# A change to a kernel

A Trainium2 kernel in raw Bass. Each change is traced through the code before it is run; then its result is given, and at the end why.

## The inputs

From the reference program:

~~~python
kernel_name = 'mk_decoder_preln_d4_seqx_r4_42b31f'
~~~

The reference program's inputs, by name, type and shape:

~~~text
x: float32 [8, 256, 256]
ctx_1024: float32 [8, 256, 256]
L0_attn_Wq: float32 [16, 16]
L0_attn_Wk: float32 [16, 16]
L0_attn_Wv: float32 [16, 16]
L0_xattn_Wq: float32 [256, 256]
L0_xattn_bq: float32 [256]
L0_xattn_Wk: float32 [256, 256]
L0_xattn_bk: float32 [256]
L0_xattn_Wv: float32 [256, 256]
L0_xattn_bv: float32 [256]
L0_xattn_Wo: float32 [256, 256]
L0_xattn_bo: float32 [256]
L0_ffn_w_router: float32 [8, 256]
L0_ffn_w_gate: float32 [8, 704, 256]
L0_ffn_w_up: float32 [8, 704, 256]
L0_ffn_w_down: float32 [8, 256, 704]
L1_attn_decay_logit: float32 [256]
L1_attn_W: float32 [256, 256]
L1_attn_b: float32 [256]
L1_attn_conv_w: float32 [256, 1, 5]
L1_attn_conv_b: float32 [256]
L1_xattn_Wq: float32 [16, 256, 16]
L1_xattn_Wk: float32 [16, 256, 16]
L1_xattn_Wv: float32 [16, 256, 16]
L1_xattn_Wo: float32 [256, 256]
L1_xattn_bo: float32 [256]
L1_ffn_w_router: float32 [256]
L1_ffn_W_qkv: float32 [768, 256]
L1_ffn_W_out: float32 [256, 256]
L1_ffn_g1: float32 [256]
L1_ffn_g2: float32 [256]
L1_ffn_W1: float32 [682, 256]
L1_ffn_W2: float32 [682, 256]
L1_ffn_W3: float32 [256, 682]
L2_attn_w_fc: float32 [256, 256]
L2_attn_w_proj: float32 [256, 256]
L2_attn_ln_g: float32 [256]
L2_attn_ln_b: float32 [256]
L2_xattn_wq: float32 [256, 1024]
L2_xattn_wk: float32 [256, 1024]
L2_xattn_wv: float32 [256, 1024]
L2_xattn_wo: float32 [1024, 256]
L2_xattn_bo: float32 [256]
L2_xattn_w1: float32 [256, 1024]
L2_xattn_b1: float32 [1024]
L2_xattn_w2: float32 [1024, 256]
L2_xattn_b2: float32 [256]
L2_xattn_ln1_g: float32 [256]
L2_xattn_ln1_b: float32 [256]
L2_xattn_ln2_g: float32 [256]
L2_xattn_ln2_b: float32 [256]
L2_ffn_Wg: float32 [8, 256]
L2_ffn_W1: float32 [8, 256, 1024]
L2_ffn_b1: float32 [8, 1024]
L2_ffn_W2: float32 [8, 1024, 256]
L2_ffn_b2: float32 [8, 256]
L3_attn_W_attn: float32 [256, 768]
L3_attn_b_attn: float32 [768]
L3_attn_W_proj: float32 [256, 256]
L3_attn_b_proj: float32 [256]
L3_attn_rel_pos_emb: float32 [16, 256, 16]
L3_xattn_weight: float32 [256, 128]
L3_xattn_kp_w: float32 [256, 256]
L3_xattn_kp_b: float32 [256]
L3_ffn_k0: bool [512, 1024]
L3_ffn_k1: bool [1024, 1024]
L3_ffn_k2: bool [1024, 256]
L3_ffn_s0: float32 []
L3_ffn_s1: float32 []
L3_ffn_s2: float32 []
~~~

## The kernel

This version passes the check below. Parts that the changes do not touch are left out, as marked.

~~~python
import itertools
from contextlib import ExitStack
import numpy as np
import concourse.bass as bass
from concourse import mybir
F32 = mybir.dt.float32
BF16 = mybir.dt.bfloat16
U8 = mybir.dt.uint8
I32 = mybir.dt.int32
U32 = mybir.dt.uint32
ALU = mybir.AluOpType
ACT = mybir.ActivationFunctionType
AX_X = mybir.AxisListType.X
P = 128
B, T, D = 8, 256, 256
TILES = B * T // P
DC = D // P
GROUPS = 4
# ... lines 19 to 21 left out
SLAB = 4096
ARENA = 9 * SLAB - 1024
# ... lines 24 to 30 left out
        self.k, self.name, self.engine, self.unit = k, name, engine, unit
        self.sem = k.ctx.enter_context(k.nc.semaphore(name))
        self.reserved = self.raised = 0
    def reserve(self, n):
        events = Events(self, self.reserved, n)
        self.reserved += n
        return events
class Events:
    def __init__(self, signal, base, n):
        self.counter, self.base, self.n = signal, base, n
# ... lines 41 to 43 left out
    def up(self):
        s = self.counter
        assert self.base <= s.raised < self.base + self.n, (s.name, s.raised, self.base, self.n)
        s.raised += 1
        s.k.last[s.engine] = (self, s.raised - self.base)
        return s.sem
# ... lines 50 to 52 left out
    def wait_ge(self, events, i=None):
        value = events.value(events.n if i is None else i)
        if value > self.seen.get(events.counter.name, 0):
            self.eng.wait_ge(events.counter.sem, value)
            self.seen[events.counter.name] = value
# ... lines 58 to 62 left out
class Uses:
    def __init__(self, k, first=0, count=8):
        self.k, self.first, self.count, self.at = k, first, count, 0
        self.table, self.counts = [], {"dve": 0, "act": 0, "sums": 0}
    def add(self, engine, banks=1, at=None):
        if at is None:
            if self.at % self.count + banks > self.count:
                self.at += self.count - self.at % self.count
            at = self.first + self.at % self.count
            self.at += banks
        self.counts[engine] += 1
        self.table.append((at, banks, engine, self.counts[engine]))
        return len(self.table) - 1
    def close(self):
        self.fill = self.k.counter("psum_filled", "pe").reserve(len(self.table))
        self.empty = {e: self.k.counter("emptied_by_" + e, e).reserve(self.counts[e]) for e in ("dve", "act")}
        self.empty["sums"] = self.k.counter("sums_divided", "dve").reserve(self.counts["sums"])
        return self
    def bank(self, u):
        at, banks = self.table[u][0:2]
        return self.k.psum[:, 512 * at:512 * (at + banks)]
    def take(self, u):
        at, banks = self.table[u][0:2]
        for j in range(at, at + banks):
            if self.k.emptied[j]:
                self.k.pe.wait_ge(*self.k.emptied[j])
            self.k.emptied[j] = self.emptied(u)
        return self.bank(u)
    def fills(self, u):
        assert self.fill.counter.raised == self.fill.base + u, (u, self.fill.counter.raised - self.fill.base)
        return self.fill.up()
    def filled(self, u):
        return self.fill, u + 1
    def empties(self, u):
        e, n = self.table[u][2:]
        assert self.empty[e].counter.raised == self.empty[e].base + n - 1, (u, e, n)
        return self.empty[e].up()
# ... lines 100 to 102 left out
    def by(self, u, engine):
        return self.table[u][2] == engine
class Core:
    def __init__(self, nc, d, ctx):
        self.nc, self.d, self.ctx = nc, d, ctx
        self.signals, self.last, self.emptied = {}, {}, [None] * 8
        self.pe, self.dve, self.act, self.pool, self.sp = (
            Queue(eng, self.counter(name + "_step", name)) for name, eng in
            (("pe", nc.tensor), ("dve", nc.vector), ("act", nc.scalar), ("pool", nc.gpsimd), ("sp", nc.sync)))
# ... lines 112 to 116 left out
        self.zT = sb("zT", [P, DC, TILES * P])
        arena = sb("arena", [P, ARENA])
        self.arena = arena[:, :]
# ... lines 120 to 150 left out
    def counter(self, name, engine, unit=1):
        if name not in self.signals:
            self.signals[name] = Signal(self, name, engine, unit)
        return self.signals[name]
    def loads(self, name, n):
        return self.counter(name, "dma", 16).reserve(n)
# ... lines 157 to 159 left out
        for mark in marks:
# ... lines 161 to 167 left out
def copied(k, engine, out, in_, scale=None, bias=None):
    nc = k.nc
    if engine == "act":
        if scale is None and bias is None:
            return nc.scalar.copy(out, in_)
        return nc.scalar.activation(out, in_, ACT.Identity, bias=0.0 if bias is None else bias,
                                    scale=1.0 if scale is None else scale)
    if scale is None and bias is None:
        return nc.vector.tensor_copy(out, in_)
    if bias is None:
        return nc.vector.tensor_scalar(out, in_, scale, None, ALU.mult)
    if scale is None:
        return nc.vector.tensor_scalar(out, in_, bias, None, ALU.add)
    return nc.vector.tensor_scalar(out, in_, scale, bias, ALU.mult, ALU.add)
# ... lines 182 to 201 left out
        k, nc, at = self.k, self.k.nc, slice(4 * g, 4 * g + 4)
# ... lines 203 to 208 left out
class Norm:
# ... lines 210 to 215 left out
        self.turned = k.counter("z_turned", "pe").reserve(DC * groups)
        self.zT = [k.counter("zT_by_" + e, e).reserve(groups) for e in ("dve", "act")]
# ... lines 218 to 222 left out
        self.done = {"z": 0, "z_act": 0, "twice": 0, "pe": GROUPS - groups, "dve": GROUPS - groups, "act": GROUPS - groups}
    def next(self, what, last):
        n = self.done[what]
        self.done[what] = max(n, last + 1)
# ... lines 227 to 233 left out
        for mark in x_in:
# ... lines 235 to 238 left out
    def dve_z(self, last):
# ... lines 240 to 243 left out
    def act_z(self, last):
# ... lines 245 to 250 left out
    def dve_zT(self, last):
# ... lines 252 to 254 left out
    def copy_turned(self, g, c):
        k = self.k
        q, engine = ((k.dve, "dve"), (k.act, "act"))[c]
        if self.gain:
            q.wait_ge(self.gain_in)
        q.wait_ge(self.turned, DC * g + c + 1)
        copied(k, engine, k.zT[:, c, 512 * g:512 * g + 512], k.psum[:, 512 * (6 + c):512 * (7 + c)],
               self.gain[0][:, c:c + 1] if self.gain else None,
               self.gain[1][:, c:c + 1] if self.gain else None).then_inc(self.zT[c].up(), 1)
    def pool_final(self, g):
        k, nc, at = self.k, self.k.nc, slice(4 * g, 4 * g + 4)
# ... lines 266 to 278 left out
    def act_twice(self, last):
        k = self.k
        self.act_z(last)
        if self.gain:
            for g in self.next("twice", last):
                if g >= 2:
                    self.act_zT(g - 2)
                    k.act.wait_ge(self.turned, DC * (g - 1))
# ... lines 287 to 293 left out
    def act_zT(self, last):
# ... lines 295 to 299 left out
    def pe_zT(self, last):
        k, nc = self.k, self.k.nc
        for g in self.next("pe", last):
# ... lines 303 to 307 left out
            for c in range(DC):
# ... lines 309 to 315 left out
                t.then_inc(self.turned.up(), 1)
# ... lines 317 to 321 left out
class StoreResult:
    def __init__(self, k):
        self.k, self.stored = k, k.loads("out_stored", GROUPS)
# ... lines 325 to 329 left out
    def sp_final(self, g, *x_in):
        k = self.k
        for mark in x_in:
            k.sp.wait_ge(*mark)
        k.nc.sync.dma_start(k.d["out"].rearrange("(i p) c -> p i c", p=P)[:, 4 * g:4 * g + 4, :],
                            k.x[:, 4 * g:4 * g + 4, :]).then_inc(self.stored.up(), 16)
        if g == GROUPS - 1:
            k.sp.wait_ge(self.stored)
class Bias:
    def __init__(self, k, norm, row):
        self.k, self.norm, self.row = k, norm, row
# ... lines 341 to 343 left out
        for mark in row_in + tuple(self.norm.z_in(TILES - 1)):
# ... lines 345 to 348 left out
class Product:
    def __init__(self, k, uses, norm, srcT, w, bias):
        self.k, self.uses, self.norm, self.srcT, self.w, self.bias = k, uses, norm, srcT, w, bias
        self.pairs = [uses.add("dve") for _ in range(TILES // 2)]
    def x_in(self, g):
        return self.uses.emptied(self.pairs[2 * g + 1])
    def pe(self, ready):
        k, nc, chunks = self.k, self.k.nc, self.w.shape[1]
        for n, u in enumerate(self.pairs):
            for mark in ready(2 * n):
                k.pe.wait_ge(*mark)
            bank = self.uses.take(u)
            for j in range(2):
                i = 2 * n + j
                pairs = [(self.srcT[:, c, P * i:P * i + P], self.w[:, c, :]) for c in range(chunks)]
                mm = products(nc, bank[:, D * j:D * j + D], pairs)
            mm.then_inc(self.uses.fills(u), 1)
            if n % 2:
                self.norm.pe_final(n // 2)
# ... lines 368 to 383 left out
class Features:
    def __init__(self, k, uses, dst, wT, src, groups=GROUPS, bias=None):
        self.k, self.uses, self.dst, self.wT, self.src, self.groups, self.bias = k, uses, dst, wT, src, groups, bias
        self.use = []
        for _ in range(groups):
            self.add(("dve", "act"))
    def add(self, engines):
        self.use.append([self.uses.add(engines[m % 2]) for m in range(DC)])
    def done(self, g):
        return [self.uses.emptied(u) for u in self.use[g]]
    def pe(self, g, ready):
        k = self.k
        for mark in ready:
            k.pe.wait_ge(*mark)
        for m, u in enumerate(self.use[g]):
            products(k.nc, self.uses.take(u), [(self.wT[:, c, P * m:P * m + P], self.src[:, c, 512 * g:512 * g + 512])
                                               for c in range(self.src.shape[1])]).then_inc(self.uses.fills(u), 1)
    def empty(self, g, engine):
        k = self.k
        q = k.dve if engine == "dve" else k.act
        for m, u in enumerate(self.use[g]):
            if self.uses.by(u, engine):
                q.wait_ge(*self.uses.filled(u))
                copied(k, engine, self.dst[:, m, 512 * g:512 * g + 512], self.uses.bank(u),
                       bias=None if self.bias is None else self.bias[:, m:m + 1]).then_inc(self.uses.empties(u), 1)
# ... lines 409 to 412 left out
class Turn:
    def __init__(self, k, uses, src, dst, tiles, scale=None, bias=None):
        self.k, self.uses, self.src, self.dst, self.scale, self.bias = k, uses, src, dst, scale, bias
        self.use = []
        for _ in range(tiles // 4):
            self.add()
    def add(self):
        self.use.append([self.uses.add(("dve", "act")[c]) for c in range(DC)])
    def done(self, g):
        return [self.uses.emptied(u) for u in self.use[g]]
    def pe(self, g, *ready):
        k = self.k
        for mark in ready:
            k.pe.wait_ge(*mark)
        for c, u in enumerate(self.use[g]):
            bank = self.uses.take(u)
            for j in range(4):
                t = k.nc.tensor.transpose(bank[:, P * j:P * j + P], self.src[:, 4 * g + j, P * c:P * c + P], k.ident)
            t.then_inc(self.uses.fills(u), 1)
    def empty(self, g, engine, c):
        k = self.k
        q, u = (k.dve if engine == "dve" else k.act), self.use[g][c]
        q.wait_ge(*self.uses.filled(u))
        copied(k, engine, self.dst[:, c, 512 * g:512 * g + 512], self.uses.bank(u),
               None if self.scale is None else self.scale[:, c:c + 1],
               None if self.bias is None else self.bias[:, c:c + 1]).then_inc(self.uses.empties(u), 1)
# ... lines 439 to 466 left out
        for mark in ready(b):
            k.pe.wait_ge(*mark)
        bank = use.take(u)
# ... lines 470 to 475 left out
        for mark in ready(b):
            k.pe.wait_ge(*mark)
        bank = use.take(u)
# ... lines 479 to 482 left out
def spectra_out(k, engine, use, uses, dst, halves):
    q = k.dve if engine == "dve" else k.act
    for b, u in uses:
        if use.by(u, engine):
            q.wait_ge(*use.filled(u))
            copied(k, engine, dst[:, :, b, :], use.bank(u).rearrange("p (a n) -> p a n", a=halves)).then_inc(use.empties(u), 1)
class L0Context:
    def __init__(self, k, uses):
        self.k, self.uses, slab, d = k, uses, k.slab, k.d
# ... lines 492 to 505 left out
class L0Attention(Stage):
# ... lines 507 to 514 left out
        self.norm = Norm(k)
# ... lines 516 to 535 left out
        k, nc, pe, use = self.k, self.k.nc, self.k.pe, self.uses
# ... lines 537 to 568 left out
        k, act, use, context = self.k, self.k.act, self.uses, self.context
# ... lines 570 to 579 left out
    def dve(self):
        k, nc, dve, use = self.k, self.k.nc, self.k.dve, self.uses
# ... lines 582 to 592 left out
        for mark in self.norm.zT_in(GROUPS - 1):
            dve.wait_ge(*mark)
        nc.vector.reduce_sum(self.sumT.rearrange("p (c b) -> p c b", c=DC),
                             k.zT[:, :, :].rearrange("p c (b t) -> p c b t", b=B), AX_X).then_inc(self.summed.up(), 1)
# ... lines 597 to 627 left out
class L0Autocorrelation(Stage):
# ... lines 629 to 636 left out
        self.bq, self.bk, self.bv = (self.rows[:, D * n:D * n + D] for n in range(3))
        self.bo = slab[6][:, 2816:3072]
# ... lines 639 to 652 left out
        self.norm = Norm(k, turned=False)
        self.bias = Bias(k, self.norm, self.bo)
# ... lines 655 to 672 left out
        k, nc, pe, use = self.k, self.k.nc, self.k.pe, self.uses
# ... lines 674 to 681 left out
        bank, w = use.take(self.w_turn), k.small[:, 384 + 3 * T:384 + 4 * T]
# ... lines 683 to 686 left out
        bank = use.take(self.w_spec)
# ... lines 688 to 700 left out
        self.product.norm = self.next.norm
        self.product.pe(lambda i: [use.emptied(self.out[2 * (i // 4) + 1])])
    def act(self):
        k, nc, act, use = self.k, self.k.nc, self.k.act, self.uses
# ... lines 705 to 710 left out
        nc.scalar.activation(w, corr, ACT.Exp, bias=neg, scale=1.0 / HD).then_inc(self.exps.up(), 1)
# ... lines 712 to 729 left out
        nc, dve, at = self.k.nc, self.k.dve, slice(1024 * n, 1024 * n + 1024)
# ... lines 731 to 743 left out
    def dve(self):
        k, nc, dve, use = self.k, self.k.nc, self.k.dve, self.uses
# ... lines 746 to 751 left out
        cols = k.slab[6][:, 3200:3328]
# ... lines 753 to 770 left out
        for u, dst in ((self.w_turn, self.wT), (self.w_spec, self.wf)):
            dve.wait_ge(*use.filled(u))
            nc.vector.tensor_copy(dst, use.bank(u)[:, 0:256].rearrange("p (a r) -> p a r", a=2)).then_inc(use.empties(u), 1)
# ... lines 774 to 792 left out
        k, nc, pool, use = self.k, self.k.nc, self.k.pool, self.uses
# ... lines 794 to 814 left out
class Router:
    def __init__(self, k, uses, norm, fetched, tiles, capacity, renormalise):
        self.k, self.uses, self.norm, self.fetched = k, uses, norm, fetched
# ... lines 818 to 843 left out
    def pe(self):
        k, nc, pe, use = self.k, self.k.nc, self.k.pe, self.uses
        pe.wait_ge(self.fetched)
        bank = use.take(self.use_logits)
        for i in range(TILES):
            self.norm.pe_zT(i // 4)
            for mark in self.norm.zT_in(i // 4):
                pe.wait_ge(*mark)
            mm = products(nc, bank[:, E * i:E * i + E], [(k.zT[:, c, P * i:P * i + P], self.wr[:, c, :]) for c in range(DC)])
        mm.then_inc(use.fills(self.use_logits), 1)
        pe.wait_ge(self.chosen)
        bank, flat = use.take(self.use_counts), self.hot.rearrange("p k i e -> p (k i e)")
        nc.tensor.matmul(bank[:, 0:256], k.earlier, flat, start=True, stop=True)
        nc.tensor.matmul(bank[:, 256:512], k.all_ones, flat, start=True, stop=True).then_inc(use.fills(self.use_counts), 1)
        bank, N = use.take(self.use_rows), 2 * TILES
        for c in range(N):
            pe.wait_ge(self.one_hot, c // 8 + 1)
            mm = nc.tensor.matmul(bank[:, 0:2 * self.tiles], self.low[:, c, :], self.parts[:, c, :],
                                  start=(c == 0), stop=(c == N - 1))
        mm.then_inc(use.fills(self.use_rows), 1)
# ... lines 864 to 877 left out
        k, nc, dve, use = self.k, self.k.nc, self.k.dve, self.uses
# ... lines 879 to 888 left out
        per_tile, before, place = (scratch[:, 768 + 256 * n:1024 + 256 * n] for n in range(3))
        by_expert, bank = "p (e n) -> p e n", use.bank(self.use_counts)
# ... lines 891 to 936 left out
    def invert(self):
        k, nc, dve, use, tiles, N = self.k, self.k.nc, self.k.dve, self.uses, self.tiles, 2 * TILES
# ... lines 939 to 951 left out
        number, second, empty = (k.slab[8][:, 2624 + 48 * n:2624 + 48 * n + tiles] for n in range(3))
        bank = use.bank(self.use_rows)
# ... lines 954 to 961 left out
        nc.vector.tensor_tensor(self.choice, empty, number, ALU.add).then_inc(self.routed.up(), 1)
# ... lines 963 to 981 left out
class Mixture(Stage):
    def rows_shared(self, per, blocks, ring=2):
# ... lines 984 to 990 left out
        self.per = per
# ... lines 992 to 1014 left out
    def sp_combine(self, dram):
        k = self.k
        rows = dram.rearrange("(r i p) c -> p r i c", p=P, r=2)
        for stored in self.y_stored:
            k.sp.wait_ge(stored)
# ... lines 1020 to 1049 left out
        cols = self.cols = k.d["L0_ffn_w"].shape[2]
        I = self.I = next(n for n in range(cols) if 2 * DC * n + tiles_of(n) * D == cols)
# ... lines 1052 to 1055 left out
        self.up = [w[:, DC * I:2 * DC * I].rearrange("p (c i) -> p c i", c=DC) for w in self.wbuf]
        self.down = [w[:, 2 * DC * I:cols].rearrange("p (m n) -> p m n", m=MT) for w in self.wbuf]
        at = cols * self.RING
# ... lines 1059 to 1070 left out
        self.norm = Norm(k)
# ... lines 1072 to 1090 left out
        at = min(P * m, self.I - P)
        return slice(at, at + P)
    def pe_turn(self, j):
        k, nc, use = self.k, self.k.nc, self.uses
# ... lines 1095 to 1101 left out
        bank, at = self.uses.take(self.gu[j][n]), self.half * n
# ... lines 1103 to 1107 left out
        k, nc, use = self.k, self.k.nc, self.uses
# ... lines 1109 to 1116 left out
        k, nc, use = self.k, self.k.nc, self.uses
        for u in self.hid_use[j]:
            k.pe.wait_ge(*use.emptied(u))
        bank = use.take(self.y_use[j])
        products(nc, bank[:, 0:D], [(self.hidT[j % 2][:, m, :], self.down[j % self.RING][:, m, :]) for m in range(self.MT)]).then_inc(use.fills(self.y_use[j]), 1)
    def pe(self):
        pe, use = self.k.pe, self.uses
        self.router.pe()
        self.pe_turn(0)
        for j in range(BLOCKS + 1):
            if j < BLOCKS:
                pe.wait_ge(self.ring[j % self.RING], j // self.RING + 1)
                pe.wait_ge(*use.emptied(self.turn[j]))
                self.pe_half(j, 0)
            if j:
                self.pe_hidden(j - 1)
            if j < BLOCKS:
                self.pe_half(j, 1)
                self.pe_turn(j + 1)
            if j:
                self.pe_out(j - 1)
        self.finals("pe")
# ... lines 1139 to 1232 left out
class L1Context:
# ... lines 1234 to 1248 left out
    def done(self):
        return self.keys.done(GROUPS - 1) + self.pairs.done()
    def pool(self):
        self.k.nc.gpsimd.memset(self.values, 0.0).then_inc(self.cleared.up(), 1)
# ... lines 1253 to 1279 left out
    def pe(self):
        k, nc, pe, use = self.k, self.k.nc, self.k.pe, self.uses
        pe.wait_ge(self.fetch.loaded)
        self.norm.pe_zT(GROUPS - 1)
        for g in range(GROUPS):
            self.context.keys.pe(g, [(self.context.fetch.loaded,)])
        for n, u in enumerate(self.out):
            self.context.pairs.pe_pair(n)
            pe.wait_ge(self.state_in, n // 2 + 1)
            pe.wait_ge(self.conv_in, n // 2 + 1)
            if n >= TILES // 4:
                pe.wait_ge(self.pool_conv_in, n // 2 - GROUPS // 2 + 1)
            bank = use.take(u)
            for j in range(2):
                i, out = 2 * n + j, bank[:, D * j:D * j + D]
                for c in range(DC):
                    nc.tensor.matmul(out, self.state[:, c, P * i:P * i + P], self.w[:, c, :], start=(c == 0), stop=(c == DC - 1))
                for c in range(DC):
                    mm = nc.tensor.matmul(out[:, P * c:P * c + P], self.conv[:, c, P * i:P * i + P], k.ident,
                                          start=False, stop=True, skip_group_check=True)
            mm.then_inc(use.fills(u), 1)
            if n % 2:
                self.next.norm.pe_final(n // 2)
# ... lines 1303 to 1381 left out
class PairValues:
# ... lines 1383 to 1387 left out
    def add(self, engine):
        self.use.append(self.uses.add(engine))
    def done(self):
        return [self.uses.emptied(u) for u in self.use[-2:]]
    def pe(self, ready):
        for n in range(len(self.use)):
            for mark in ready(2 * n):
                self.k.pe.wait_ge(*mark)
            self.pe_pair(n)
    def pe_pair(self, n):
        k, u = self.k, self.use[n]
        bank = self.uses.take(u)
        for j in range(2):
            i = 2 * n + j
            pairs = [(self.src[:, c, P * i:P * i + P], self.w[:, c, :]) for c in range(DC)]
            mm = products(k.nc, bank[:, D * j:D * j + D], pairs)
        mm.then_inc(self.uses.fills(u), 1)
    def empty(self, engine, cleared):
        for n in range(len(self.use)):
            self.empty_pair(n, engine, cleared)
    def empty_pair(self, n, engine, cleared):
        k, u = self.k, self.use[n]
        q = k.dve if engine == "dve" else k.act
        if self.uses.by(u, engine):
            q.wait_ge(*cleared)
            q.wait_ge(*self.uses.filled(u))
            copied(k, engine, self.dst[:, 16 * n:16 * n + 16, 0:3:2, :],
                   self.uses.bank(u).rearrange("p (x n e) -> p x n e", n=2, e=HD)).then_inc(self.uses.empties(u), 1)
class Queries:
# ... lines 1417 to 1421 left out
    def add(self):
        self.use.append([self.uses.add(("dve", "act")[m % 2]) for m in range(DC)])
    def done(self, g):
        return [self.uses.emptied(u) for u in self.use[g]]
    def pe(self, g, ready):
        k = self.k
        for mark in ready:
            k.pe.wait_ge(*mark)
        for m, u in enumerate(self.use[g]):
            products(k.nc, self.uses.take(u), [(self.wT[:, c, P * m:P * m + P], self.src[:, c, 512 * g:512 * g + 512])
                                               for c in range(self.src.shape[1])]).then_inc(self.uses.fills(u), 1)
    def empty(self, g, engine):
        k = self.k
        q, m = (k.dve, 0) if engine == "dve" else (k.act, 1)
        u = self.use[g][m]
        q.wait_ge(*self.uses.filled(u))
        for p in range(2):
            last = copied(k, engine, self.dst[p][:, m, 512 * g:512 * g + 512], self.uses.bank(u), k.head_scale[:, p:p + 1],
                          None if self.bias is None else self.bias[:, 2 * p + m:2 * p + m + 1])
        last.then_inc(self.uses.empties(u), 1)
class Attention:
# ... lines 1443 to 1471 left out
    def done(self, n):
        return self.uses.emptied(self.at_sum[n])
# ... lines 1474 to 1477 left out
    def heads(self, h):
        n, t, keys, chunks = self.groups[h // 2]
# ... lines 1480 to 1484 left out
    def minus_top(self, h):
        per = 4 * len(self.groups[h // 2][3])
        return self.k.small[:, 1024 + 8 * (h % 4):1024 + 8 * (h % 4) + per]
    def pe_score(self, h):
        k, nc, use = self.k, self.k.nc, self.uses
        n, t, keys, chunks = self.groups[h // 2]
# ... lines 1491 to 1496 left out
        for head, s, p, c, at in self.heads(h):
            strip = slice(32 * s, 32 * s + 32)
# ... lines 1499 to 1515 left out
    def pe_total(self, g):
        k, nc, use = self.k, self.k.nc, self.uses
        n, t, keys, chunks = self.groups[g]
# ... lines 1519 to 1522 left out
        for c in chunks:
            for p in range(2):
                for a, kt in enumerate(keys):
                    for s in range(4):
                        turned, at = at_of[c, p, s]
# ... lines 1528 to 1536 left out
    def pe(self, before, between={}):
        for mark in before:
            self.k.pe.wait_ge(*mark)
        U = self.units
        for h in range(U + 4):
            if h in between:
                between[h]()
            if h < U:
                self.pe_score(h)
            if 2 <= h < U + 2:
                self.pe_turn(h - 2)
            if self.total_at(h) is not None:
                self.pe_total(self.total_at(h))
    def act_exp(self, h):
        k, nc, act, use = self.k, self.k.nc, self.k.act, self.uses
        n, t, keys, chunks = self.groups[h // 2]
# ... lines 1553 to 1588 left out
    def dve_turned(self, h):
# ... lines 1590 to 1592 left out
        for s, u in enumerate(self.at_turn[h]):
# ... lines 1594 to 1596 left out
            nc.vector.tensor_copy(self.turned[h % 4][:, 512 * s:512 * s + 512], use.bank(u)).then_inc(use.empties(u), 1)
        if h % 2 and self.last_of(g):
# ... lines 1599 to 1601 left out
            if n >= 2:
                dve.wait_ge(*self.done(n - 2))
# ... lines 1604 to 1624 left out
class L1Attention(Stage):
    def __init__(self, k):
# ... lines 1627 to 1634 left out
        scores, turned = ([s[n][:, 1024 * m:1024 * m + 1024] for m in range(4)] for n in (2, 3))
# ... lines 1636 to 1639 left out
    def pe(self):
        self.k.pe.wait_ge(self.fetch.loaded)
        for g in range(GROUPS):
            self.norm.pe_zT(g)
            self.queries.pe(g, self.norm.zT_in(g))
        self.attention.pe(self.before)
        self.product.norm = self.next.norm
        self.product.pe(lambda i: [self.attention.done(i // 4 * 4 + 3)])
# ... lines 1648 to 1662 left out
    def sp(self):
        self.k.sp.wait_ge(*self.attention.done(TILES - 1))
        self.next.fetch.sp()
class L1MixtureOfDepths(Stage):
    EPS = 1e-6
    def __init__(self, k):
# ... lines 1669 to 1720 left out
        scores, turned = ([a[:, 0:1024], a[:, 1024:2048], b[:, 0:1024], b[:, 1024:2048]] for a, b in
# ... lines 1722 to 1769 left out
    def pe_out(self, n):
        k, use, u = self.k, self.uses, self.out_use[n]
        k.pe.wait_ge(*self.attention.done(2 * n + 1))
# ... lines 1773 to 1983 left out
    def pool(self):
        k, nc, pool = self.k, self.k.nc, self.k.pool
        for n in range(6):
            nc.gpsimd.memset(self.values[:, 512 * n:512 * n + 512], 0.0).then_inc(self.cleared.up(), 1)
# ... lines 1988 to 1999 left out
class L2Attention(Stage):
# ... lines 2001 to 2030 left out
    def pe_score(self, v):
# ... lines 2032 to 2036 left out
        for j in range(self.MT // 2):
            m, us = self.MT // 2 * half + j, self.score_use[v][2 * j:2 * j + 2]
            banks = [use.take(u) for u in us]
# ... lines 2040 to 2064 left out
    def pe(self):
        self.k.pe.wait_ge(self.fetch.loaded)
        for v in range(len(self.units) + 1):
            if v < len(self.units):
                self.pe_score(v)
            if v:
                self.pe_total(v - 1)
# ... lines 2072 to 2122 left out
class L2Cosine(Stage):
    HEAD = 64
    def __init__(self, k):
# ... lines 2126 to 2160 left out
        def context():
            for _ in range(2):
                self.k_use.append(u.add("dve", 2))
                self.v_use.append(u.add("act", 2))
        def queries():
            self.q_use.extend(u.add("dve", 2) for _ in range(2))
        context()
        queries()
        self.again = Turn(k, u, k.z, k.zT, 0, scale=g2, bias=b2n)
        for b in range(B):
            self.kv_use.append([u.add("dve") for _ in range(MT // 4)])
            self.qT_use.append([u.add("act") for _ in range(MT // 2)])
            if b + 1 < B:
                context()
            self.oT_use.append([u.add("act") for _ in range(MT // 2)])
            if b + 1 < B:
                queries()
# ... lines 2178 to 2181 left out
        for g in range(GROUPS + 1):
            if g < GROUPS:
                if g == 1:
                    self.again.add()
                self.h_use.append([u.add("act") for _ in range(MT)])
            if g:
                self.out_use.append([u.add("dve") for _ in range(2)])
        u.close()
        self.ctx_normed = k.counter("ctx_normed", "dve").reserve(TILES)
        self.mlp_loaded = k.loads("mlp_weights_loaded", 2)
# ... lines 2192 to 2210 left out
    def pe_queries(self, b):
        for i in (2 * b, 2 * b + 1):
            self.pe_rows(self.q_use[i], self.wq, self.k.zT, i)
    def pe(self):
# ... lines 2215 to 2220 left out
        for mark in self.ctx_turn.done(GROUPS - 1) + self.norm.zT_in(GROUPS - 1):
# ... lines 2222 to 2265 left out
        for g in range(GROUPS + 1):
            if g < GROUPS:
                if g == 1:
                    self.again.pe(GROUPS - 1, (self.renormed, GROUPS))
                for mark in self.again.done(g):
                    pe.wait_ge(*mark)
                for m, u in enumerate(self.h_use[g]):
                    products(nc, use.take(u), [(self.w1[:, c, P * m:P * m + P], k.zT[:, c, 512 * g:512 * g + 512])
# ... lines 2274 to 2304 left out
    def act(self):
# ... lines 2306 to 2310 left out
        self.norm.act_zT(GROUPS - 1)
        for mark in self.ctx_turn.done(GROUPS - 1) + self.norm.zT_in(GROUPS - 1):
# ... lines 2313 to 2349 left out
    def dve_unit(self, r, dst, u, free):
# ... lines 2351 to 2359 left out
        nc.vector.tensor_tensor(dst.rearrange("p (h e) -> p h e", h=H), heads,
# ... lines 2361 to 2375 left out
    def dve(self):
# ... lines 2377 to 2388 left out
        self.norm.dve_zT(GROUPS - 1)
        for mark in self.ctx_turn.done(GROUPS - 1) + self.norm.zT_in(GROUPS - 1):
# ... lines 2391 to 2436 left out
    def pool(self):
# ... lines 2438 to 2445 left out
        self.pool_bias(k.z, self.bo, 0, self.z_biased)
        for b in range(B):
# ... lines 2448 to 2450 left out
            if b < GROUPS - 1:
                self.pool_bias(k.z, self.bo, b + 1, self.z_biased)
# ... lines 2453 to 2468 left out
class L2Mixture(Mixture):
    def __init__(self, k):
# ... lines 2471 to 2480 left out
        hid = k.arena[:, 4 * SLAB:4 * SLAB + 2 * 4352]
        self.hid = [hid[:, 4352 * n:4352 * n + MT * CAPACITY].rearrange("p (m t) -> p m t", m=MT) for n in range(2)]
        self.b1_flat, self.b1 = k.small[:, 0:E * MT], k.small[:, 0:E * MT].rearrange("p (e m) -> p e m", e=E)
        self.b2_flat = k.arena[:, 4 * SLAB + 2 * 4352:4 * SLAB + 2 * 4352 + E * D]
# ... lines 2485 to 2489 left out
        tail = k.arena[:, 4 * SLAB + 2 * 4352 + E * D:4 * SLAB + 2 * 4352 + E * D + 2 * D + 32]
# ... lines 2491 to 2493 left out
        for e in range(E):
            self.h_use.append([[u.add("act") for _ in range(MT)] for _ in range(2)])
# ... lines 2496 to 2498 left out
            self.y_use.append([u.add("dve") for _ in range(RT)])
        u.close()
        self.biases_in = k.loads("expert_biases", 2)
        self.ring = [k.loads(f"expert_weights{n}", E) for n in range(2)]
# ... lines 2503 to 2516 left out
    def empty_turn(self, e, engine):
        k, use = self.k, self.uses
        q, c = (k.dve, 0) if engine == "dve" else (k.act, 1)
        if e < E:
# ... lines 2521 to 2524 left out
            copied(k, engine, self.rowsT[e % 2][:, c, :], use.bank(u)[:, 0:CAPACITY]).then_inc(use.empties(u), 1)
    def pe(self):
# ... lines 2527 to 2529 left out
        for e in range(E):
# ... lines 2531 to 2534 left out
            for half in range(2):
                span = slice(self.half * half, self.half * half + self.half)
# ... lines 2537 to 2551 left out
    def pe_strips(self, e):
        nc, use, u, per = self.k.nc, self.uses, self.strip_use[e], self.MT // 4
        bank = use.take(u)
        for j in range(per):
            for s in range(4):
                mm = nc.tensor.matmul(bank[32 * s:32 * s + 32, 0:D], self.hid[e % 2][:, per * s + j, CAPACITY - 32:CAPACITY],
                                      self.w2[e % 2][:, per * s + j, :], start=(j == 0), stop=(j == per - 1))
        mm.then_inc(use.fills(u), 1)
    def act(self):
# ... lines 2561 to 2564 left out
        for e in range(E):
            for half in range(2):
                span = slice(self.half * half, self.half * half + self.half)
# ... lines 2568 to 2578 left out
            copied(k, "act", self.strips[e % 2], use.bank(u)[:, 0:D]).then_inc(use.empties(u), 1)
# ... lines 2580 to 2621 left out
        self.finals("pool")
    def sp(self):
        k, nc, sp = self.k, self.k.nc, self.k.sp
        for out, src in ((self.b1_flat, k.d["L2_ffn_b1"]), (self.b2_flat, k.d["L2_ffn_b2"].to_broadcast([P, E * D]))):
            nc.sync.dma_start(out, src).then_inc(self.biases_in.up(), 16)
        self.store_rows()
        for e in range(E):
            if e >= 2:
                sp.wait_ge(*self.uses.filled(self.y_use[e - 2][-1]))
            nc.sync.dma_start(self.w1[e % 2], by_chunk(k.d["L2_ffn_W1"][e])).then_inc(self.ring[e % 2].up(), 16)
# ... lines 2632 to 2638 stand in the diff
        self.bo, cols = s[0][:, 3328:3584], s[0][:, 3584:3590]
# ... lines 2640 to 2671 stand in the diff
        self.before = self.queries.done(GROUPS - 1) + self.keys.done(GROUPS - 1) + self.pairs.done()
# ... lines 2673 to 2684 stand in the diff
        pe.wait_ge(self.fetch.loaded)
# ... lines 2686 to 2728 stand in the diff
        self.product.act()
    def dve(self):
        use = self.uses
        self.projected("dve")
# ... lines 2733 to 2738 stand in the diff
        k, nc, pool = self.k, self.k.nc, self.k.pool
        pool.wait_ge(self.fetch.loaded)
# ... lines 2741 to 2766 stand in the diff
            sp.wait_ge(*use.filled(self.attention.at_score[per * (b - 1) - 1]))
            self.load_positions(b)
        sp.wait_ge(*use.filled(self.attention.at_score[per * B - 1]))
        self.next.fetch.sp()
class L3Convolution(Stage):
    def __init__(self, k):
        self.k, s, d = k, k.slab, k.d
        self.ctxT = s[6].rearrange("p (c t) -> p c t", c=DC)
        self.taps, self.kp, self.kb = s[7][:, 0:256], weight(s[7], 256, DC, D), s[7][:, 768:1024]
        self.tf = s[7][:, 1024:1536].rearrange("p (a n) -> p a n", a=2)
        self.gain = s[8][:, 0:2048].rearrange("p (b n) -> p b n", b=B)
        self.mean = k.small[:, 0:16].rearrange("p (c b) -> p c b", c=DC)
        self.terms = [s[3 + n][:, 0:2560].rearrange("p (j b n) -> p j b n", j=5, b=2) for n in range(2)]
        self.out = [s[5][:, 512 * n:512 * n + 512].rearrange("p (b n) -> p b n", b=2) for n in range(4)]
        self.fetch = Fetch(k, (self.taps, d["L3_xattn_weightT"]), (self.kp, by_chunk(d["L3_xattn_kp_wT"])),
                           (self.kb, d["L3_xattn_kp_b"].to_broadcast([P, D])), *[(self.ctxT[:, c, :], d[f"ctxT_{c}"]) for c in range(DC)])
        self.norm = Norm(k, turned=False)
        u = self.uses = Uses(k, count=6)
        self.tf_use, self.gain_use = u.add("dve"), [u.add("dve") for _ in range(B // 2)]
        self.spec_use, self.out_use = [], []
        for n in range(B // 2):
            self.spec_use.append([u.add("dve") for _ in range(2)])
            self.out_use.append([u.add("dve") for _ in range(2)])
# ... lines 2790 to 2823 left out
    def act(self):
        self.norm.act_z(GROUPS - 1)
# ... lines 2826 to 2830 left out
    def dve(self):
# ... lines 2832 to 2835 left out
        self.norm.dve_z(GROUPS - 1)
# ... lines 2837 to 2877 left out
class BinaryFeedForward(Stage):
    def __init__(self, k):
# ... lines 2880 to 2892 left out
        h1 = k.arena[:, 2 * SLAB:5 * SLAB]
# ... lines 2894 to 2903 left out
        self.h_use, self.second_use, self.third_use = [[u.add("act") for _ in range(MT)]], [], []
        for g in range(GROUPS):
            if g + 1 < GROUPS:
                self.h_use.append([u.add("act") for _ in range(MT)])
            self.second_use.append([u.add("act") for _ in range(MT)])
            self.third_use.append([u.add("dve") for _ in range(2)])
# ... lines 2910 to 2932 left out
    def pe_first(self, g, ms=slice(None)):
# ... lines 2934 to 2940 left out
    def pe(self):
        k, nc, pe, use, MT = self.k, self.k.nc, self.k.pe, self.uses, self.MT
        pe.wait_ge(self.w0_in)
        self.pe_first(0, slice(0, 6))
        self.norm.pe_zT(GROUPS - 1)
        self.pe_first(0, slice(6, MT))
# ... lines 2947 to 2995 left out
    def act(self):
        k, nc, act, use, MT = self.k, self.k.nc, self.k.act, self.uses, self.MT
        self.norm.act_zT(GROUPS - 1)
# ... lines 2999 to 3012 left out
    def dve_split_z(self, g):
        k, nc, dve, use = self.k, self.k.nc, self.k.dve, self.uses
        for c in range(DC):
# ... lines 3016 to 3020 left out
            nc.vector.tensor_copy(x, k.zT[:, c, 512 * g:512 * g + 512]).then_inc(self.z_exact.up(), 1)
# ... lines 3022 to 3037 left out
    def dve(self):
        k, nc, dve, use = self.k, self.k.nc, self.k.dve, self.uses
        self.norm.dve_zT(GROUPS - 1)
# ... lines 3041 to 3088 left out
def begin(k, first):
    nc, d = k.nc, k.d
    x_loaded = [k.loads(f"x_loaded{g}", 1) for g in range(GROUPS)]
    constants, tables_in = k.loads("constants_loaded", 3), k.counter("constants_set", "pool").reserve(3)
    masks_in = k.counter("masks_written", "dve").reserve(2)
    k.fourier_loaded, k.zeroed = k.loads("fourier_loaded", 2), k.loads("zeroed", 2)
# ... lines 3095 to 3133 left out
def layouts(inputs):
# ... lines 3135 to 3163 left out
    for w in ("bq", "bk", "bv", "bo"):
# ... lines 3165 to 3208 left out
    for w in ("bo", "b2"):
# ... lines 3210 to 3218 left out
    o["L3_attn_bo"] = a["L3_attn_b_proj"][None]
    o["L3_attn_cols"] = np.concatenate([columns(a["L3_attn_b_attn"]), ], 1)
    rel = a["L3_attn_rel_pos_emb"].transpose(0, 2, 1)
    by_head = np.zeros((DC, P // HD, HD, 2, T), f)
    for n in range(P // HD):
        by_head[:, n, :, n % 2] = rel.reshape(DC, P // HD, HD, T)[:, n]
    o["L3_attn_rel"] = by_head.transpose(1, 2, 0, 3, 4).reshape(P, -1)
# ... lines 3226 to 3243 left out
~~~

## The check

Each version is built for the chip and then run in the instruction-level simulator with its race detector on. The run must end, and the outputs must be finite and agree with the reference within bounds. A version can fail by a data race, a semaphore race, a deadlock, NaN or inf, wrong values, a read of memory that it has not written, or a refusal by the build. The simulator fills memory that was never written with NaN and refuses most reads of bytes that still belong to an earlier tile.

## Change 1, to the kernel above

~~~diff
--- before.py
+++ after.py
@@ -2632,7 +2632,7 @@
             nc.sync.dma_start(self.w2[e % 2], by_chunk(k.d["L2_ffn_W2"][e])).then_inc(self.ring[e % 2].up(), 16)
         self.sp_combine(k.l2_out)
 class L3Attention(Stage):
-    HG, SLOTS = 8, 4
+    HG, SLOTS, QUERIES_BEHIND, VALUES_BEHIND = 8, 4, 1, (3, 5)
     def __init__(self, k):
         self.k, s, d = k, k.slab, k.d
         self.w, self.wo = weight(s[0], 1024, DC, 3 * D), weight(k.small, 512, DC, D)
@@ -2640,32 +2640,41 @@
         self.bv = cols[:, 4:6]
         self.q = [s[n].rearrange("p (c t) -> p c t", c=DC) for n in (1, 2)]
         self.kT = s[3].rearrange("p (c t) -> p c t", c=DC)
-        self.rel_flat, self.rel = s[2][:, 0:4 * T], s[2][:, 0:4 * T].rearrange("p (c n r) -> p c n r", c=DC, n=2)
+        rel = s[0][:, 0:4 * T]
+        self.rel = rel.rearrange("p (c n r) -> p c n r", c=DC, n=2)
         self.bq, self.cols = k.small[:, 1408:1412], cols
         self.values = k.arena[:, 4 * SLAB:4 * SLAB + 6144]
-        self.staged = [k.arena[:, 6 * SLAB + 2048 * n:6 * SLAB + 2048 * n + self.HG * T] for n in range(self.SLOTS)]
-        self.wide = [s[6], s[7]]
+        staged = k.arena[:, 6 * SLAB:6 * SLAB + 6144]
+        self.staged = [staged[:, 0:2048], staged[:, 2048:4096], staged[:, 4096:5120], staged[:, 5120:6144]]
+        self.wide = [[s[5][:, 2048:4096], s[7][:, 2048:4096]], self.staged[0:2]]
         self.narrow = [[s[8][:, 0:1024], s[8][:, 1024:2048]], [s[8][:, 2048:3072], s[0][:, 0:1024]]]
         self.fetch = Fetch(k, (self.w, by_chunk(d["L3_attn_W"])), (self.wo, by_chunk(d["L3_attn_Wo"])),
-                           (self.bo, d["L3_attn_bo"].to_broadcast([P, D])), (cols, d["L3_attn_cols"]))
+                           (self.bo, d["L3_attn_bo"].to_broadcast([P, D])), (cols, d["L3_attn_cols"]), (rel, d["L3_attn_rel"]))
         self.norm = Norm(k)
         u = self.uses = Uses(k)
-        self.keys = Features(k, u, self.kT, self.w[:, :, D:2 * D], k.zT, bias=cols[:, 2:4])
+        self.keys = Features(k, u, self.kT, self.w[:, :, D:2 * D], k.zT, 0, bias=cols[:, 2:4])
         self.areas = [(b, a, c) for b in range(B) for a in range(2) for c in range(DC)]
-        self.area_use = [[u.add(("dve", "act")[n % 2]) for n in range(4)] for _ in self.areas]
-        self.queries = Queries(k, u, self.q, self.w[:, :, 0:D], k.zT, bias=self.bq)
+        self.area_use = []
+        self.queries = Queries(k, u, self.q, self.w[:, :, 0:D], k.zT, 0, bias=self.bq)
         v = self.values.rearrange("p (x n e) -> p x n e", n=3, e=HD)
-        self.pairs = PairValues(k, u, v, self.w[:, :, 2 * D:3 * D], k.zT, TILES)
+        self.pairs = PairValues(k, u, v, self.w[:, :, 2 * D:3 * D], k.zT, 0)
+        for g in range(GROUPS):
+            self.keys.add(("dve", "act"))
+            for j in range(8):
+                self.area_use.append([u.add(("dve", "act")[n % 2]) for n in range(4)])
+                if j == self.QUERIES_BEHIND:
+                    self.queries.add()
+                if j in self.VALUES_BEHIND:
+                    self.pairs.add(("dve", "act")[self.VALUES_BEHIND.index(j)])
         self.bias_use = u.add("dve")
         z_flat = k.z[:, :, :].rearrange("p i c -> p (i c)")
         scores = [z_flat[:, 1024 * m:1024 * m + 1024] for m in range(4)]
-        turned = [a[:, 1024 * m:1024 * m + 1024] for a in (s[5][:, 2048:4096], s[0][:, 1024:3072]) for m in range(2)]
+        turned = self.staged[2:4] + [s[0][:, 1024 + 1024 * m:2048 + 1024 * m] for m in range(2)]
         self.attention = Attention(k, u, CAUSAL_WORK, self.q, self.kT, v, k.zT, scores, turned, positions=self.position)
         self.bias = Bias(k, self.norm, self.bo)
         self.product = Product(k, u, None, k.zT, self.wo, self.bias)
         u.close()
-        self.rel_loaded = k.loads("distances_loaded", 1)
-        self.cleared = k.counter("values_cleared", "pool").reserve(1)
+        self.cleared = k.counter("values_cleared", "pool").reserve(6)
         self.bias_in = k.counter("query_bias_scaled", "pool").reserve(1)
         self.stored = [k.loads(f"positions_stored{n}", len(self.areas) // self.SLOTS) for n in range(self.SLOTS)]
         self.pos_loaded = [k.loads(f"positions_loaded{n}", 4 * B // 2) for n in range(2)]
@@ -2673,12 +2682,13 @@
     def dist(self, a):
         return T - P * a
     def area(self, n):
-        return self.staged[n % self.SLOTS][:, 0:self.HG * self.dist(self.areas[n][1])]
+        return self.staged[n % self.SLOTS]
     def position(self, t, a, h):
         b = t // 2
         self.k.pe.wait_ge(self.pos_loaded[b % 2], 4 * (b // 2) + 4)
         if a < t % 2 or t % 2 == 0:
-            return self.wide[b % 2][:, T * h + P * (t % 2):T * h + P * (t % 2) + P]
+            at = T * (h % 8) + P * (t % 2)
+            return self.wide[b % 2][h // 8][:, at:at + P]
         return self.narrow[b % 2][h // 8][:, P * (h % 8):P * (h % 8) + P]
     def pe(self):
         k, nc, pe, use = self.k, self.k.nc, self.k.pe, self.uses
@@ -2686,43 +2696,49 @@
         for g in range(GROUPS):
             self.norm.pe_zT(g)
             self.keys.pe(g, self.norm.zT_in(g))
-        pe.wait_ge(self.rel_loaded)
-        for n, (b, a, c) in enumerate(self.areas):
-            for mark in self.keys.done(b // 2):
+            for mark in self.keys.done(g):
                 pe.wait_ge(*mark)
-            banks, dist = [use.take(u) for u in self.area_use[n]], self.dist(a)
-            for s, u in enumerate(self.area_use[n]):
-                strip = slice(32 * s, 32 * s + 32)
-                nc.tensor.matmul(banks[s][:, 0:2 * dist], self.kT[strip, c, T * b + P * a:T * b + P * a + P],
-                                 self.rel[strip, c, :, 0:dist], start=True, stop=True).then_inc(use.fills(u), 1)
-        for g in range(GROUPS):
-            self.queries.pe(g, [])
-        self.pairs.pe(lambda i: [])
+            for j in range(8):
+                self.pe_area(8 * g + j)
+                if j == self.QUERIES_BEHIND:
+                    self.queries.pe(g, [])
+                if j in self.VALUES_BEHIND:
+                    self.pairs.pe_pair(2 * g + self.VALUES_BEHIND.index(j))
         products(nc, use.take(self.bias_use)[:, 0:D], [(self.bv[:, c:c + 1].to_broadcast([P, P]), self.wo[:, c, :])
                                                        for c in range(DC)]).then_inc(use.fills(self.bias_use), 1)
         self.attention.pe(self.before)
         self.product.norm = self.next.norm
         self.product.pe(lambda i: [self.attention.done(i // 4 * 4 + 3)])
+    def pe_area(self, n):
+        use, (b, a, c) = self.uses, self.areas[n]
+        banks, dist = [use.take(u) for u in self.area_use[n]], self.dist(a)
+        for s, u in enumerate(self.area_use[n]):
+            strip = slice(32 * s, 32 * s + 32)
+            self.k.nc.tensor.matmul(banks[s][:, 0:2 * dist], self.kT[strip, c, T * b + P * a:T * b + P * a + P],
+                                    self.rel[strip, c, :, 0:dist], start=True, stop=True).then_inc(use.fills(u), 1)
+    def empty_area(self, n, engine):
+        q, use, dist = self.k.dve if engine == "dve" else self.k.act, self.uses, self.dist(self.areas[n][1])
+        if n >= self.SLOTS:
+            q.wait_ge(self.stored[n % self.SLOTS], n // self.SLOTS)
+        for s, u in enumerate(self.area_use[n]):
+            if use.by(u, engine):
+                q.wait_ge(*use.filled(u))
+                copied(self.k, engine, self.area(n)[:, 2 * s * dist:2 * s * dist + 2 * dist],
+                       use.bank(u)[:, 0:2 * dist], 0.25).then_inc(use.empties(u), 1)
     def projected(self, engine):
         q = self.k.dve if engine == "dve" else self.k.act
-        head, use = (self.norm.dve_zT if engine == "dve" else self.norm.act_zT), self.uses
         q.wait_ge(self.fetch.loaded)
-        for g in range(GROUPS):
-            head(g)
+        (self.norm.dve_z if engine == "dve" else self.norm.act_z)(GROUPS - 1)
+        q.wait_ge(self.bias_in)
+        for g in range(GROUPS):
+            (self.norm.dve_zT if engine == "dve" else self.norm.act_zT)(g)
             self.keys.empty(g, engine)
-        for n, (b, a, c) in enumerate(self.areas):
-            dist = self.dist(a)
-            if n >= self.SLOTS:
-                q.wait_ge(self.stored[n % self.SLOTS], n // self.SLOTS)
-            for s, u in enumerate(self.area_use[n]):
-                if use.by(u, engine):
-                    q.wait_ge(*use.filled(u))
-                    copied(self.k, engine, self.area(n)[:, 2 * s * dist:2 * s * dist + 2 * dist],
-                           use.bank(u)[:, 0:2 * dist], 0.25).then_inc(use.empties(u), 1)
-        q.wait_ge(self.bias_in)
-        for g in range(GROUPS):
-            self.queries.empty(g, engine)
-        self.pairs.empty(engine, (self.cleared, 1))
+            for j in range(8):
+                self.empty_area(8 * g + j, engine)
+                if j == self.QUERIES_BEHIND:
+                    self.queries.empty(g, engine)
+                if j in self.VALUES_BEHIND:
+                    self.pairs.empty_pair(2 * g + self.VALUES_BEHIND.index(j), engine, (self.cleared,))
     def act(self):
         self.projected("act")
         self.attention.act(self.before)
@@ -2733,6 +2749,8 @@
         self.k.dve.wait_ge(*use.filled(self.bias_use))
         self.k.nc.vector.tensor_tensor(self.bo, use.bank(self.bias_use)[:, 0:D], self.bo,
                                        ALU.add).then_inc(use.empties(self.bias_use), 1)
+        for stored in self.stored[2:]:
+            self.k.dve.wait_ge(stored)
         self.attention.dve(self.before)
         self.product.dve()
     def pool(self):
@@ -2741,26 +2759,29 @@
         nc.gpsimd.tensor_scalar(self.bq[:, 0:2], self.cols[:, 0:2], k.head_scale[:, 0:1], None, ALU.mult)
         nc.gpsimd.tensor_scalar(self.bq[:, 2:4], self.cols[:, 0:2], k.head_scale[:, 1:2], None,
                                 ALU.mult).then_inc(self.bias_in.up(), 1)
-        nc.gpsimd.memset(self.values, 0.0).then_inc(self.cleared.up(), 1)
+        for n in range(6):
+            nc.gpsimd.memset(self.values[:, 1024 * n:1024 * n + 1024], 0.0).then_inc(self.cleared.up(), 1)
         self.bias.pool(self.uses.emptied(self.bias_use))
         self.product.pool()
     def load_positions(self, b):
         k, nc = self.k, self.k.nc
         for c in range(DC):
-            for a, dst in ((0, self.wide[b % 2][:, self.HG * T * c:self.HG * T * c + self.HG * T]), (1, self.narrow[b % 2][c])):
+            for a, dst in ((0, self.wide[b % 2][c]), (1, self.narrow[b % 2][c])):
                 row = self.HG * self.dist(a)
                 skewed = bass.AP(k.positions[b][a][c].tensor, 0, [[row - 1, P], [1, row]])
                 nc.sync.dma_start(dst, skewed).then_inc(self.pos_loaded[b % 2].up(), 16)
     def sp(self):
         k, nc, sp, use = self.k, self.k.nc, self.k.sp, self.uses
-        nc.sync.dma_start(self.rel_flat, k.d["L3_attn_rel"]).then_inc(self.rel_loaded.up(), 16)
         for n, (b, a, c) in enumerate(self.areas):
             for u in self.area_use[n][-2:]:
                 sp.wait_ge(*use.emptied(u))
             nc.sync.dma_start(k.positions[b][a][c], self.area(n)).then_inc(self.stored[n % self.SLOTS].up(), 16)
+            if n == 6 * self.SLOTS - 1:
+                for stored in self.stored:
+                    sp.wait_ge(stored, 1)
+                self.load_positions(0)
         for stored in self.stored:
             sp.wait_ge(stored)
-        self.load_positions(0)
         self.load_positions(1)
         per = self.attention.units // B
         for b in range(2, B):
~~~

### Trace

1. Hunks in order.
 - Constants: `QUERIES_BEHIND = 1`, `VALUES_BEHIND = (3, 5)`.
 - `__init__`:
   - `rel` moves from `s[2][:, 0:1024]` to `s[0][:, 0:1024]` and joins `Fetch`.
   - `staged` becomes slots of 2048, 2048, 1024 and 1024 columns from `6 * SLAB`.
   - `wide` becomes pairs, in `s[5]`/`s[7]` and in `staged[0:2]`.
   - `turned[0:2]` becomes `staged[2:4]`.
   - Uses are added in interleaved order. `rel_loaded` goes, and `cleared` becomes 6.
 - `area` and `position`: new indexing.
 - `pe`, `pe_area`, `empty_area`, `projected`: per group, keys, eight areas, one query group and two value pairs.
 - `dve`: waits on `stored[2:]`.
 - `pool`: six memsets.
 - `load_positions` and `sp`: new destinations, with batch 0 loaded after store 23.

2. Addresses. Taking slab n to start at `SLAB * n`, as `ARENA` and the old `wide` suggest, `staged[0]` is `s[6][0:2048]`, `staged[1]` is `s[6][2048:4096]`, `staged[2]` is `s[7][0:1024]` and `staged[3]` is `s[7][1024:2048]`. Areas run (b,0,0), (b,0,1), (b,1,0), (b,1,1), so n % 4 of 0 and 1 has dist 256 and 8*256 = 2048 columns, while 2 and 3 has dist 128 and 1024 columns. `self.staged[n % self.SLOTS]` thus has exactly the row length that DRAM gets.

3. Order of uses against order of filling. `add` for g=0 gives keys at banks 0,1, area 0 at 2..5, area 1 at 6,7,0,1, queries at 2,3, areas 2 and 3, pair 0, areas 4 and 5, pair 1, areas 6 and 7. `pe` takes them in the same sequence, and `projected` empties them in it, so the asserts in `fills` and `empties` hold. Engines of a pair are dve then act in both places.

4. Do the norm's transposes in banks 6 and 7 meet area data still unread? From g=2 on, `pe_zT(g)` comes after areas that used those banks. `copy_turned` reads `psum[:, 512 * (6 + c):...]`. The lines of `pe_zT` that would wait on `k.emptied` are left out, so this stays open and carries no weight. The opposite direction is closed: `self.keys.pe(g, self.norm.zT_in(g))` makes PE wait for the zT copies before any `take`.

5. Is there a cycle? DVE and ACT do all of `dve_z`/`act_z`, then wait on `bias_in`, which Pool raises after `fetch.loaded`. Area 4 waits for `stored[0]` at 1; SP issued store 0 after area 0's last two uses were emptied. Area 31 waits for `stored[3]` at 7, raised by store 27. SP's extra waits after n=23 want only count 1 on each slot, from stores 0..3. Nothing in that chain depends on a later item.

6. Can the `stored` semaphores mix two DMAs? Store n+4 follows the emptying of area n+4, which waited for store n in full, on both engines, and SP waits for a dve use and an act use. One store per slot is in flight, so an intermediate count cannot be made of two.

7. Early `load_positions(0)` writes `s[5][2048:4096]`, `s[7][2048:4096]` and `s[8][0:2048]`. Values occupy `s[4]` and `s[5][0:2048]`; staging stops at `s[7][2048]`. It reads DRAM of areas 0..3, covered by the four waits. Disjoint from everything printed for this phase.

8. `load_positions(1)` writes `staged[0:2]`, `s[8][2048:3072]` and `s[0][0:1024]` (the distance table). It follows `for stored in self.stored: sp.wait_ge(stored)`, so area 31's matmuls and all stores have ended.

9. `position`: h=9, t odd, a=0 gives `wide[..][1]` at 256*1+128, the same column as the old 256*9+128 in a flat 4096. The count 4*(b//2)+4 on `pos_loaded` still matches four loads per batch.

10. The values: six memsets of 1024 cover 6144, and `(self.cleared,)` waits for all six. The fetch of `rel` into `s[0][0:1024]` during the previous stage depends on left-out buffer lines of `L2Mixture`; no claim is made on it.

11. New `turned[0:2]` = `s[7][0:2048]`. At the start, DVE waits for `self.stored[2:]` in full before `attention.dve`, so the stores have read slots 2 and 3. Who writes these bytes at the end? `sp` closes with `sp.wait_ge(*use.filled(self.attention.at_score[per * B - 1]))` and then `self.next.fetch.sp()`. The following stage, `L3Convolution`, fetches `self.taps` = `s[7][:, 0:256]`, `self.kp` = `weight(s[7], 256, DC, D)`, i.e. 256..768, `self.kb` = `s[7][:, 768:1024]`, and `ctxT` in `s[6]`. Together the first three are exactly `turned[0]`.

12. Is `turned[0]` finished when that wait passes? Let U = `self.units`, a multiple of 8. In `Attention.pe`, trip h=U-2 runs score U-2 and then turn U-4. Trip h=U-1 runs score U-1 first and then turn U-3. The SP wait is met by score U-1's last matmul.
 - `dve_turned(U-4)` writes `self.turned[(U-4) % 4]` = `turned[0]`. Nothing ties it to before score U-1.
 - Units U-4 and U-3 form one group (`self.groups[h // 2]`). Its `pe_total` multiplies both turned tiles, so it needs unit U-3's transpose, which PE issues only after score U-1. PE's read of `turned[0]` is therefore always later than the event SP waits for.
 Could something hold the DMA back? The score signal says nothing about the totals that PE issues after it. `Fetch.sp()` is called with no marks here; its body is left out, but the call sites place the waits themselves, as in `L1Attention.sp` with `attention.done(TILES - 1)`.

13. Was that overlap there earlier? Before, `turned` was `s[5][2048:4096]` and `s[0][1024:3072]`, neither fetched by the next stage; `s[6]` and `s[7]` held positions, last read by scores, so the score wait was enough. It still is for `s[6]` (`wide[1]`, read last by batch 7's scores). It no longer is for `s[7][0:1024]`. There is no ordering between this DMA write and PE's read.

14. Weighing: shapes, store slots, positions and the wait graph close. The certain fault is the next stage's fetch writing `s[7][0:1024]` while the last groups still write and read `turned[0]`. It exists on every schedule, since no wait orders the pair, and the race detector should report it before values are compared. The open points (banks 6 and 7, the early table fetch) would mostly be data races as well.

Verdict before the run: it fails with a data race (chance of passing: 5 in 100).

### Result

The version failed with a data race.

~~~text
RaceCondition: Single-core race (core 0)
WRITE(arena) without proper synchronization with prior op WRITE(arena) which is DVE instruction #1955, but this WRITE is only synchronized with DVE instructions through #1953. The current op is SDMA packets on HWDGE queue of SP (qSPDynamicHW) engines 0,1,2,3,4,5,6,7,8,9,10,11,12,13,14,15 (#207 on engine 0).
Prior Instruction I-17581 : DVE TensorCopy wait:S[values_summed]>=61 out=[dt.float32@arena_set+28672:[[35840, 128], [1, 512]]] in=[dt.float32@psum_set+2048:[[4096, 128], [1, 512]]]  update:S[emptied_by_dve]++1
Current Instruction I-17870 :  SP DMACopy wait:S[psum_filled]>=1466 out=[dt.float32@arena_set+28672:[[35840, 128], [1, 256]]] in=[dt.float32@L3_xattn_weightT_in_set:[[256, 128], [1, 256]]] queue=qSPDynamicHW mode=Copy oob_is_err=True cce_op=AluOpType.bypass single_packet=False ant_dge_precooked=True  update:S[weights_loaded]+=16
~~~

## Trying a fix

Steps 11 and 12 found it: 28672 is 7 * 4096, so the 512-column DVE TensorCopy fills `turned[0]`, and SP's 256-column DMACopy from `L3_xattn_weightT` is `taps`. Its wait, `psum_filled` >= 1466, marks scores; the fetch must follow the last total, as `attention.done(TILES - 1)` does.

~~~diff
--- before.py
+++ after.py
@@ -2788,5 +2788,5 @@
             sp.wait_ge(*use.filled(self.attention.at_score[per * (b - 1) - 1]))
             self.load_positions(b)
-        sp.wait_ge(*use.filled(self.attention.at_score[per * B - 1]))
+        sp.wait_ge(*self.attention.done(TILES - 1))
         self.next.fetch.sp()
 class L3Convolution(Stage):
~~~

The last sum is emptied after PE's final total, which follows every score and every read of the turned tiles, so one wait covers both slabs 6 and 7. `L1Attention.sp` uses the same mark. The sum does not need the next fetch, so no cycle is visible. The remaining risk is a later fault hidden by this race, most likely in the next stage's use of the moved buffers; it weighs little against a pass. Chance of passing: 87 in 100.

The patched version passed the check.

The run confirms that the later wait removes the reported race and leaves no other failure in the check; the patched version was not run on a chip. The patch cures the fault. It gives up overlapping the whole next fetch, the `ctxT` load into `s[6]` included, with the last turns and totals. The forecast's "follows every score and every read" assumes that tile 15 ends `CAUSAL_WORK`, a left-out line. Two phrases before the patch need correcting. The 512-column copy fills only the first half of the 1024 columns of `turned[0]`. "Must follow the last total" asks more than the fault needs: by step 12 the last group uses `turned[2]` and `turned[3]` in `s[0]`, so the last total that reads `turned[0]` is the one before it. Another place to mend, not run, is the layout: with the halves of `s[7]` exchanged between `staged[2:4]` and `wide[0][1]`, `turned[0]` would lie outside the printed fetch targets.

## Why change 1 failed

A wait orders an overwrite only behind the work that its semaphore counts and the work ordered before that, and the last score's fill is ordered after neither the last copies into `turned[0]` nor the total that reads them. The rule comes from the message and the code. Before the change `turned` lay in `s[5]` and `s[0]`, outside the printed fetch targets, and that placement protected the early wait. The Trainium skill's overview calls unsynced concurrent access a real hazard, so a chip could mix weights with attention data (not run).

The trace in hindsight. The forecast was right. Steps 11 and 12 decided it and hold. Step 13 named the DMA against PE's read; the message reports the earlier DVE write, which step 12 also covered. "A multiple of 8" in step 12 leans on left-out lines of `Attention`, and its account of `Fetch.sp()` on the left-out body of `Fetch`. The doubts of steps 4 and 10, banks 6 and 7 and the early table fetch, are unchanged in the patched version, which the check accepts; that settles them for the simulator only.

To carry over. When a scratch buffer moves onto memory that the next stage fetches into, check that the wait before that fetch covers the buffer's last write and last read, not just the last use of whatever lay there before.
